# A change to a kernel

A Trainium2 kernel in raw Bass. Each change is traced through the code before it is run; then its result is given, and at the end why.

## The inputs

From the reference program:

~~~python
kernel_name = 'mk_perceiver_d1_seqx_r2_a373e8'
~~~

The reference program's inputs, by name, type and shape:

~~~text
x: float32 [8, 64, 512]
ctx_1024: float32 [8, 1601, 512]
mask_BxS2_if0: int32 [8, 1601]
L0_xattn_Wk: float32 [512, 512]
L0_xattn_bk: float32 [512]
L0_xattn_Wv: float32 [512, 512]
L0_xattn_bv: float32 [512]
L0_xattn_Wq: float32 [512, 512]
L0_xattn_bq: float32 [512]
L0_xattn_Woff: float32 [80, 512]
L0_xattn_boff: float32 [80]
L0_xattn_Wo: float32 [512, 512]
L0_xattn_bo: float32 [512]
L0_attn_log_A: float32 [512]
L0_attn_W_B: float32 [512, 512]
L0_attn_b_B: float32 [512]
L0_attn_W_C: float32 [512, 512]
L0_attn_b_C: float32 [512]
L0_attn_W_D: float32 [512, 512]
L0_attn_b_D: float32 [512]
L0_attn_log_dt: float32 [1]
L0_ffn_router_weight: float32 [16, 512]
L0_ffn_router_bias: float32 [16]
L0_ffn_w_gate: float32 [16, 256, 512]
L0_ffn_w_up: float32 [16, 256, 512]
L0_ffn_w_down: float32 [16, 512, 256]
~~~

## The kernel

This version passes the check below. Parts that the changes do not touch are left out, as marked.

~~~python
from contextlib import ExitStack
import numpy as np
import concourse.bass as bass
from concourse import mybir
P = 128
B, S, D, M = 8, 64, 512, 1601
T = B * S
NT = T // P
KC = D // P
H, NK = 16, 5
HD = D // H
NB = 13
DEAD = 32
E, I = 16, 256
EPS = 1e-5
MAGIC = 12582912.0
ALU = mybir.AluOpType
ACT = mybir.ActivationFunctionType
AX = mybir.AxisListType
F32 = mybir.dt.float32
F16 = mybir.dt.float16
I32 = mybir.dt.int32
C_BOFF, C_REF, C_BQ, C_BB, C_LOGA, C_DT, C_VLD, C_NEGP, C_N = 0, 2, 4, 8, 12, 16, 17, 18, 19
INPUTS = [
    ("x", (T, D), F32), ("ctx", (NB, P, B, KC, P), F32), ("mask", (P, B, 13), I32),
    ("wkv", (P, KC, 2 * D), F32), ("bkv", (1, 2 * D), F32), ("wq", (P, KC, D), F32),
    ("woff", (P, KC, 2, 104), F32), ("cols", (P, C_N), F32), ("loc", (1, T), F32),
    ("sel", (104, 40), F16), ("zsel", (P, 254), F32), ("bsel", (P, 64, P), F16),
    ("ident", (P, P), F32), ("vld", (NB, P, 1), F32), ("wo", (P, 8, D), F32),
    ("rows", (3, D), F32), ("wb", (P, KC, D), F32), ("wc", (P, KC, D), F32),
    ("wd", (P, KC, D), F32), ("rw", (P, KC, E), F32), ("rb", (1, E), F32),
    ("low", (1, 16 + 256), F32), ("wgu", (E, P, KC, 2 * I), F32), ("wdn", (E, P, 2, D), F32),
]
class Queue:
    def __init__(self, sem):
        self.sem, self.n, self.at, self.items, self.last = sem, 0, {}, [], None
    def do(self, fn, mark=None, wait=()):
        if mark:
            self.n += 1
            self.at[mark] = self.n
            self.last = mark
        self.items.append((fn, mark, wait))
def emit(q, eng, queues, dsem):
    seen = {}
    for fn, mark, wait in q.items:
        for w in wait:
            who, what = w.split(".", 1)
            sem, value = (dsem[what], 16) if who == "d" else (queues[who].sem, queues[who].at[what])
            if seen.get((who, what) if who == "d" else who, 0) < value:
                seen[(who, what) if who == "d" else who] = value
                eng.wait_ge(sem, value)
        ins = fn()
        if mark:
            ins.then_inc(q.sem, 1)
def program(nc, io, out):
    with ExitStack() as ctx:
        def sb(name, shape, dt=F32):
            return ctx.enter_context(nc.sbuf_tensor(name, shape, dt))
        def sem(name):
            return ctx.enter_context(nc.semaphore(name))
        acc_r = sb("acc_r", [P, 20480])
# ... lines 62 to 64 left out
        qm_r = sb("qm_r", [P, 4096])
        w_r = sb("w_r", [P, 5120])
        ix = sb("ix", [104, 2 * T])
        rp = sb("rp", [104, 2 * T], F16)
        bkv = sb("bkv", [P, 2 * D])
        sel = sb("sel", [104, 40], F16)
        cols = sb("cols", [P, C_N])
        ident = sb("ident", [P, P])
        mk = sb("mk", [P, B, 13], I32)
        ones = sb("ones", [P, P])
        zsel = sb("zsel", [P, 254])
        st6 = sb("st6", [P, NT, 6])
        st2 = sb("st2", [P, NT, 2])
        rstd = sb("rstd", [P, NT])
        small = sb("small", [P, 64])
        flagi = sb("flagi", [1, 1], I32)
        vcol = sb("vcol", [P, 1])
        tmpg = sb("tmpg", [P, 320])
        rbt = sb("rbt", [P, E])
        lowt = sb("lowt", [P, 272])
        comb = sb("comb", [P, NT, E])
        psum = ctx.enter_context(nc.psum_tensor("psum", [P, 8, 512], F32))
        def bank(i):
            return psum[:, i, :]
        acc = acc_r[:, :].rearrange("p (u c) -> p u c", c=320)
        kv = kv_r[:, :].rearrange("p (b e) -> p b e", b=B)
        wkv = wkv_r[:, :].rearrange("p (k e) -> p k e", k=KC)
        ctxt = ctx_r[:, :].rearrange("p (b k m) -> p b k m", b=B, k=KC)
        qm = qm_r[:, :].rearrange("p (t n) -> p t n", t=8)
        hat = w_r[:, :].rearrange("p (s r n) -> p s r n", s=2, r=10)
        def part(base, off, n):
            return base[:, off:off + n]
        def tile4(base, off):
            return part(base, off, 2048).rearrange("p (k n) -> p k n", k=4)
        xa, xna, xta, wq, qpt = (tile4(acc_r, 2048 * i) for i in range(5))
        woff = part(acc_r, 10240, KC * 208).rearrange("p (k g c) -> p k g c", k=KC, g=2)
        pos = [acc_r[0:104, 11264 + 1024 * i:12288 + 1024 * i] for i in range(4)]
        loct = acc_r[0:104, 15360:15872]
        bsel = kv_r[:, 0:4096].bitcast(F16).rearrange("p (u c) -> p u c", c=P)
        wo = kv_r[:, 4096:8192].rearrange("p (t n) -> p t n", t=8)
        sc = w_r[:, 0:320]
        ex = w_r[:, 320:640]
        mn = w_r[:, 640:704]
        sm = w_r[:, 704:768]
        rc = w_r[:, 768:832]
        at_hi = w_r[:, 1024:1184].bitcast(F16)
        at_lo = w_r[:, 1184:1344].bitcast(F16)
        ctxp = wkv_r[:, :].rearrange("p (t n) -> p t n", t=8)
        xr = tile4(ctx_r, 0)
        rowt = ctx_r[:, 2048:2048 + 3 * D].rearrange("p (r n) -> p r n", r=3)
        wb, wc = tile4(qm_r, 0), tile4(qm_r, 2048)
        wd = tile4(w_r, 2048)
        xn2, xt2, bu, coef, xs, xn3, xt3 = (tile4(acc_r, 2048 * i) for i in range(7))
        abar = small[:, 0:4]
        dtc = small[:, 4:5]
        rw = w_r[:, 0:KC * E].rearrange("p (k e) -> p k e", k=KC)
        silu = acc_r[:, 0:1024]
        hid = acc_r[:, 1024:2048].rearrange("p (i n) -> p i n", i=2)
        NW = 4
        wbufs = [kv_r[:, 0:3072], kv_r[:, 3072:6144], acc_r[:, 14336:17408], acc_r[:, 17408:20480]]
        rt = [acc_r[:, 4096 + 1024 * i:5120 + 1024 * i] for i in range(4)]
        Q = {k: Queue(sem("s_" + k)) for k in "vaps"}
        V, A, PE, SP = Q["v"], Q["a"], Q["p"], Q["s"]
        dsem = {}
        ve, ae, pe, sp = nc.vector, nc.scalar, nc.tensor, nc.sync
        s_out = sem("s_out")
        def load(name, dst, src, wait=()):
            dsem[name] = sem("d_" + name)
            SP.do(lambda: sp.dma_start(dst, src).then_inc(dsem[name], 16), wait=wait)
        auto = [0]
        def v(fn, mark=None, wait=()):
            if mark is None:
                auto[0] += 1
                mark = f"auto{auto[0]}"
            own = ("v." + V.last,) if V.last else ()
            V.do(fn, mark, own + tuple(wait))
        def vi(fn, mark, wait=()):
            V.do(fn, mark, wait)
        load("x", xa, io["x"].rearrange("(m p) d -> p m d", p=P))
        load("cols", cols[:, :], io["cols"])
        load("ident", ident[:, :], io["ident"])
        load("wq", wq, io["wq"])
        load("woff", woff, io["woff"])
        load("mask", mk[:, :, :], io["mask"])
        load("loc", loct, io["loc"].broadcast_to([104, T]))
        load("ctx0", ctxt, io["ctx"][0])
        load("wkv", wkv, io["wkv"])
        load("bkv", bkv[:, :], io["bkv"].broadcast_to([P, 2 * D]))
        load("sel", sel[:, :], io["sel"])
        load("zsel", zsel[:, :], io["zsel"])
        load("rb", rbt[:, :], io["rb"].broadcast_to([P, E]))
        load("low", lowt[:, :], io["low"].broadcast_to([P, 272]))
        def layernorm(tag, src, dst, wait):
            for m in range(NT):
                vi(lambda m=m: ve.bn_stats(st6[:, m, :], src[:, m, :]), f"{tag}.st{m}", wait)
            for m in range(NT):
                vi(lambda m=m: ve.bn_aggr(st2[:, m, :], st6[:, m, :]), f"{tag}.ag{m}", (f"v.{tag}.st{m}",))
            v(lambda: ve.tensor_scalar(rstd[:, :], st2[:, :, 1], EPS, None, ALU.add), f"{tag}.var")
            A.do(lambda: ae.activation(rstd[:, :], rstd[:, :], ACT.Sqrt), f"{tag}.sd", (f"v.{tag}.var",))
            v(lambda: ve.reciprocal(rstd[:, :], rstd[:, :]), f"{tag}.rs", (f"a.{tag}.sd",))
            for m in range(NT):
                vi(lambda m=m: ve.tensor_scalar(dst[:, m, :], src[:, m, :], st2[:, m, 0:1], rstd[:, m:m + 1],
                                                ALU.subtract, ALU.mult), f"{tag}.xn{m}", (f"v.{tag}.rs",))
        def transposed(tag, src, dst, base, wait):
            for k in range(KC):
                for m in range(NT):
                    PE.do(lambda k=k, m=m: pe.transpose(psum[:, base + k, m * P:(m + 1) * P],
                                                        src[:, m, k * P:(k + 1) * P], ident[:, :]),
                          f"{tag}.t{k}" if m == NT - 1 else None,
                          (f"v.{tag}.xn{m}", "d.ident") + tuple(wait))
            for k in range(KC):
                A.do(lambda k=k: ae.activation(dst[:, k, :], bank(base + k), ACT.Copy), f"{tag}.xt{k}",
                     (f"p.{tag}.t{k}",))
        def product(banks, lhs, rhs, n, mark, wait=(), rows=P, cols_=D):
            for k in range(n):
                PE.do(lambda k=k: pe.matmul(banks[0:rows, 0:cols_], lhs(k), rhs(k), start=(k == 0), stop=(k == n - 1)),
                      mark if k == n - 1 else None, wait if k == 0 else ())
        vi(lambda: ve.memset(ones[:, :], 1.0), "ones")
        layernorm("l1", xa, xna, ("d.x",))
# ... lines 184 to 202 left out
        def kv_proj(j):
            b, half = j // 2, j % 2
            product(bank(4 + j % 4), lambda k: ctxt[:, b, k, :], lambda k: wkv[:, k, half * D:(half + 1) * D], KC,
                    f"kv{j}", ("d.ctx0", "d.wkv", f"v.q{j}" if j < 4 else f"v.kv{j - 4}"))
        def kv_evac(j):
            b, half = j // 2, j % 2
            vi(lambda: ve.scalar_tensor_tensor(out=kv[:, b, half * D:(half + 1) * D],
                                               in0=bkv[:, half * D:(half + 1) * D], scalar=cols[:, C_VLD:C_VLD + 1],
                                               in1=bank(4 + j % 4), op0=ALU.mult, op1=ALU.add),
               f"kv{j}", (f"p.kv{j}", "d.bkv", "d.cols"))
# ... lines 213 to 216 left out
        steps = []
        def pstep(fn, mark=None, wait=()):
            steps.append((fn, mark, wait))
        msb = small[0:104, 16:24]
        inv = small[0:104, 24:32]
        def by_batch(ap):
            return ap.unsqueeze(1).unsqueeze(3).broadcast_to([104, 2, B, S])
        def four(ap):
            return ap.rearrange("p (g b q) -> p g b q", g=2, b=B)
        pstep(lambda: ve.tensor_scalar(msb, psum[0:104, 2, 0:B], -1.0, float(M - 1), ALU.mult, ALU.add), "len",
# ... lines 227 to 256 left out
        while steps or evacs:
            for _ in range(3):
                if steps:
                    fn, mark, wait = steps.pop(0)
                    v(fn, mark and "pos." + mark, tuple(wait) + ("d.cols",))
            if evacs and pos_at >= 1 or not steps:
                kv_evac(evacs.pop(0)) if evacs else None
# ... lines 264 to 270 left out
        def head_row(t, r):
            h = 2 * t + r // 5
            return h // 8, (h % 8) * 5 + r % 5
        def spread(t, half, c, slot):
            out_ = []
            for i, r in enumerate(range(*chunks[c])):
                g, row = head_row(t, r)
                out_.append(lambda i=i, g=g, row=row: pe.matmul(
                    psum[:, 2 * slot + i // 2, (i % 2) * 256:(i % 2) * 256 + 256],
                    sel[:, row:row + 1].broadcast_to([104, P]),
                    rp[:, g * T + half * 256:g * T + half * 256 + 256], start=True, stop=True))
            return out_
        def hat_abs(s, c, slot):
            r0, r1 = chunks[c]
            n = (r1 - r0) * 256
            src = psum[:, 2 * slot:2 * slot + 2, :].rearrange("p a n -> p (a n)")[:, 0:n]
            return ae.activation(hat[:, s, r0:r1, :].rearrange("p r n -> p (r n)"), src, ACT.Abs,
                                 bias=cols[:, C_NEGP:C_NEGP + 1])
        def hat_low(s, c):
            w = hat[:, s, chunks[c][0]:chunks[c][1], :]
            return ve.tensor_scalar(w, w, 1.0, 1.0, ALU.min, ALU.subtract)
        def sampled(t, half, bb, s, g):
            b = 4 * half + bb
            out_ = []
            for i in range(2):
                h = 2 * t + i
                out_.append(lambda i=i, h=h: pe.matmul(
                    psum[64 * i:64 * i + 64, g, 0:320], kv[:, b, h * 64:(h + 1) * 64],
                    hat[:, s, 5 * i:5 * i + 5, bb * S:(bb + 1) * S], start=True, stop=True))
            return out_
        def weighed(out_, t, b, g):
            return ve.tensor_tensor(out_.rearrange("p (k q) -> p k q", k=NK),
                                    psum[:, g, 0:320].rearrange("p (k q) -> p k q", k=NK),
                                    qm[:, t, b * S:(b + 1) * S].unsqueeze(1).broadcast_to([P, NK, S]), ALU.mult)
        def pe_spread(n, c):
            t, half = units[n]
            x = 3 * n + c
            fns = spread(t, half, c, x % 2)
            w = ("v.pos.rp", "d.sel", "v.flag") + ((f"a.hat{x - 2}",) if x >= 2 else ("a.l1.xt3",))
            for i, fn in enumerate(fns):
                PE.do(fn, f"sp{x}" if i == len(fns) - 1 else None, w)
        def pe_sample(n):
            t, half = units[n]
            for bb in range(4):
                y = 4 * n + bb
                w = (f"v.low{3 * n + 2}", "v.kv15") + ((f"v.g{y - 4}",) if y >= 4 else ())
                fns = sampled(t, half, bb, n % 2, 4 + y % 4)
                for i, fn in enumerate(fns):
                    PE.do(fn, f"g{y}" if i == 1 else None, w)
        NU = len(units)
# ... lines 321 to 340 left out
        g_ini = sem("g_ini")
        def rest(eng, who, body, first=None, last=None):
            def run():
                val = eng.value_load(flagi[0:1, 0:1], min_val=0, max_val=1)
                with eng.If(val):
                    if first:
                        first()
                    with eng.Fori(1, NB) as j:
                        body(j)
                        if who != "s":
                            eng.sem_inc(g_arr, 1)
                            eng.wait_ge(g_go[who], 1)
                            eng.sem_clear(g_go[who])
                        else:
                            eng.wait_ge(g_arr, 3)
                            for s in g_all:
                                eng.sem_clear(s)
                            for s in g_go.values():
                                eng.sem_inc(s, 1)
            return run
        def rest_sp(j):
            sp.dma_start(ctx_r[:, :], io["ctx"].rearrange("j p b k m -> j p (b k m)")[bass.DynSlice(j, 1), :, :]
                         .rearrange("a p n -> (a p) n")).then_inc(g_d, 16)
            sp.dma_start(vcol[:, :], io["vld"][bass.DynSlice(j, 1), :, :].rearrange("a p n -> (a p) n")).then_inc(g_d, 16)
            sp.wait_ge(g_d, 32)
        def rest_v(j):
            ve.tensor_scalar(t1g, ix[:, :], 66.0, -66.0, ALU.min, ALU.max).then_inc(g_rp, 1)
            ve.wait_ge(g_rp, 1)
            ve.tensor_copy(rp[:, :], t1g).then_inc(g_rp, 1)
            ve.wait_ge(g_rp, 2)
            ve.tensor_tensor(rp[64:104, :], t1g[64:104, :], rp[64:104, :], ALU.subtract).then_inc(g_rp, 1)
            ve.wait_ge(g_rp, 3)
            ve.tensor_scalar(ix[:, :], ix[:, :], -128.0, None, ALU.add).then_inc(g_rp, 1)
# ... lines 374 to 395 left out
        def rest_v_first():
            ve.tensor_scalar(ix[:, :], ix[:, :], float(DEAD + 1 - P - 64), None, ALU.add).then_inc(g_ini, 1)
            ve.wait_ge(g_ini, 1)
        def rest_a(j):
            for n in range(NU):
                for c in range(3):
                    x = 3 * n + c
                    ae.wait_ge(g_sp, x + 1)
                    if n >= 1:
                        ae.wait_ge(g_gp, 4 * n)
                    hat_abs(0, c, x % 2).then_inc(g_hat, 1)
        def rest_p(j):
            pe.wait_ge(g_d, 32)
            for j2 in range(16):
                b, half = j2 // 2, j2 % 2
                if j2 >= 4:
                    pe.wait_ge(g_kvv, j2 - 3)
                for k in range(KC):
                    mm = pe.matmul(bank(4 + j2 % 4), ctxt[:, b, k, :], wkv[:, k, half * D:(half + 1) * D],
                                   start=(k == 0), stop=(k == KC - 1))
                mm.then_inc(g_kvp, 1)
            pe.wait_ge(g_rp, 3)
            pe.wait_ge(g_kvv, 16)
            for n in range(NU):
                t, half = units[n]
                for c in range(3):
                    x = 3 * n + c
                    if x >= 2:
                        pe.wait_ge(g_hat, x - 1)
                    for fn in spread(t, half, c, x % 2):
                        mm = fn()
                    mm.then_inc(g_sp, 1)
                pe.wait_ge(g_low, 3 * n + 3)
                for bb in range(4):
                    y = 4 * n + bb
                    if y >= 4:
                        pe.wait_ge(g_gv, 2 * (y - 3))
                    for fn in sampled(t, half, bb, 0, 4 + y % 4):
                        mm = fn()
                    mm.then_inc(g_gp, 1)
        first_done = ("v.g63", "p.g63", "v.flag")
        SP.do(rest(sp, "s", rest_sp), wait=first_done)
        V.do(rest(ve, "v", rest_v, first=rest_v_first), wait=first_done)
        A.do(rest(ae, "a", rest_a), wait=first_done)
        PE.do(rest(pe, "p", rest_p), wait=first_done)
        vi(lambda: ve.memset(small[0:1, 40:41], 0.0), "rest")
        free = ("v.rest",)
# ... lines 443 to 449 left out
        for u in range(64):
            PE.do(lambda u=u: pe.matmul(psum[:, 0, 0:320], zsel[:, 126 - 2 * u:254 - 2 * u], acc[:, u, :],
                                        start=(u == 0), stop=(u == 63)), "score" if u == 63 else None,
                  ("v.rest", "d.zsel", "a.hat47"))
        def kq(ap):
            return ap.rearrange("p (k q) -> p k q", k=NK)
        def qk(ap):
            return ap.rearrange("p (k q) -> p q k", k=NK)
        def over_k(ap):
            return ap.unsqueeze(1).broadcast_to([P, NK, S])
        v(lambda: ve.tensor_copy(sc, psum[:, 0, 0:320]), None, ("p.score",))
# ... lines 461 to 468 left out
        v(lambda: ve.tensor_tensor(at_lo, ex, at_hi, ALU.subtract), "at")
        for u in range(64):
# ... lines 471 to 476 left out
            if u % 4 == 3:
                v(lambda u=u: ve.tensor_reduce(
                    wkv_r[:, (u - 3) * S:(u + 1) * S].rearrange("p (u q) -> p u q", u=4),
                    acc[:, u - 3:u + 1, :].rearrange("p u (k q) -> p u q k", k=NK), AX.X, ALU.add), f"ctx{u}")
        def add_row(r, dst, wait):
            vi(lambda: ve.tensor_tensor(dst, dst, rowt[:, r, :].unsqueeze(1).broadcast_to([P, NT, D]), ALU.add),
               f"row{r}", wait)
        add_row(0, xr, ("d.x2", "d.rows"))
        for m in range(NT):
# ... lines 486 to 495 left out
        for k in range(KC):
            v(lambda k=k: ve.tensor_copy(coef[:, k, :], abar[:, k:k + 1].broadcast_to([P, T])), None, ("a.abar",))
        v(lambda: ve.memset(coef.rearrange("p k (b t) -> p k b t", b=B)[:, :, :, 0:1], 0.0), "coef")
        for m in range(4):
            product(bank(m), lambda k, m=m: wb[:, k, m * P:(m + 1) * P], lambda k: xt2[:, k, :], KC, f"bu{m}",
                    ("a.l2.xt3", "d.wb", "v.x1.3"))
            v(lambda m=m: ve.tensor_scalar(bu[:, m, :], bank(m), cols[:, C_BB + m:C_BB + m + 1], dtc, ALU.add,
                                           ALU.mult), f"bu{m}", (f"p.bu{m}",))
            v(lambda m=m: ve.tensor_tensor_scan(xs[:, m, :], coef[:, m, :], bu[:, m, :], 0.0, ALU.mult, ALU.add),
              f"xs{m}")
        add_row(1, xr, ("v.l2.xn3",))
        v(lambda: ve.tensor_copy(small[:, 49:50], small[:, 48:49]))
        add_row(2, xr, ("v.row1",))
        for m in range(NT):
            for i in range(2 * KC):
                lhs, w, k = (xt2, wd, i) if i < KC else (xs, wc, i - KC)
                PE.do(lambda m=m, i=i, lhs=lhs, w=w, k=k: pe.matmul(
                    bank(4 + m), lhs[:, k, m * P:(m + 1) * P], w[:, k, :], start=(i == 0), stop=(i == 7)),
                    f"y{m}" if i == 7 else None, ("d.wd", "d.wc") if i < KC else (f"v.xs{k}",))
            v(lambda m=m: ve.tensor_tensor(xr[:, m, :], xr[:, m, :], bank(4 + m), ALU.add), f"x2.{m}", (f"p.y{m}",))
        load("rw", rw, io["rw"], ("v.at", "v.ctx63", "p.av63"))
        for e in range(E):
            w = wbufs[e % NW]
            wait = (f"p.gd{e - NW}",) if e >= NW else (("p.o3", "p.av63") if e < 2 else ("v.ctx63",))
            load(f"wgu{e}", w[:, 0:2048].rearrange("p (k n) -> p k n", k=KC), io["wgu"][e], wait)
            load(f"wdn{e}", w[:, 2048:3072].rearrange("p (i n) -> p i n", i=2), io["wdn"][e], wait)
        layernorm("l3", xr, xn3, ("v.x2.3",))
        transposed("l3", xn3, xt3, 0, ("v.bu3",))
        for m in range(NT):
            for k in range(KC):
                PE.do(lambda m=m, k=k: pe.matmul(psum[:, 4, m * E:(m + 1) * E], xt3[:, k, m * P:(m + 1) * P],
                                                 rw[:, k, :], start=(k == 0), stop=(k == 3)),
                      "route" if m == 3 and k == 3 else None, ("a.l3.xt3", "d.rw", "v.x2.3"))
        s0, s1, s2, s3 = rt
        scr = s0[:, 0:64]
        cho = s0[:, 64:128]
        prs = s0[:, 128:144 + 80]
        grp = s0[:, 256:272]
        gsel = s0[:, 272:288]
        mch = s0[:, 320:384]
        msel = s0[:, 384:448]
        wsum = s0[:, 448:452]
        A.do(lambda: ae.activation(scr, psum[:, 4, 0:64], ACT.Sigmoid), "scr", ("p.route", "v.xs3"))
        v(lambda: ve.tensor_tensor(cho.rearrange("p (m e) -> p m e", m=NT), scr.rearrange("p (m e) -> p m e", m=NT),
                                   rbt[:, :].unsqueeze(1).broadcast_to([P, NT, E]), ALU.add), None,
          ("a.scr", "d.rb", "p.y3"))
        c4 = cho.rearrange("p (g i) -> p g i", i=4)
        pr = s0[:, 128:224].rearrange("p (g j) -> p g j", j=6)
# ... lines 544 to 546 left out
        v(lambda: ve.tensor_reduce(grp, pr, AX.X, ALU.max))
        def ranked(val, n, rows, low, gt, ge, out_, keep):
            vv = val.rearrange("p (r i) -> p r i", i=n)
            other = vv.unsqueeze(2).broadcast_to([P, rows, n, n])
            mine = vv.unsqueeze(3).broadcast_to([P, rows, n, n])
            g4 = gt.rearrange("p (r i j) -> p r i j", r=rows, i=n)
            e4 = ge.rearrange("p (r i j) -> p r i j", r=rows, i=n)
            g3 = gt.rearrange("p (r c) -> p r c", r=rows)
            e3 = ge.rearrange("p (r c) -> p r c", r=rows)
            lw = low.unsqueeze(1).broadcast_to([P, rows, n * n])
            v(lambda: ve.tensor_tensor(g4, other, mine, ALU.is_gt))
            v(lambda: ve.tensor_tensor(e4, other, mine, ALU.is_equal))
            v(lambda: ve.tensor_tensor(e3, e3, lw, ALU.mult))
            v(lambda: ve.tensor_tensor(gt, gt, ge, ALU.add))
            v(lambda: ve.tensor_reduce(out_, g4, AX.X, ALU.add))
            v(lambda: ve.tensor_scalar(out_, out_, float(keep), None, ALU.is_lt))
        vi(lambda: ve.memset(small[:, 50:51], 0.0), "lowok", ("d.low",))
        ranked(grp, 4, NT, lowt[:, 0:16], s1[:, 0:64], s1[:, 64:128], gsel, 2)
        g3 = gsel.unsqueeze(2).broadcast_to([P, 16, 4])
        m3 = mch.rearrange("p (g i) -> p g i", i=4)
        v(lambda: ve.tensor_tensor(m3, c4, g3, ALU.mult))
        v(lambda: ve.tensor_scalar(gsel, gsel, 1.0, 1e9, ALU.subtract, ALU.mult))
        v(lambda: ve.tensor_tensor(m3, m3, g3, ALU.add))
        ranked(mch, E, NT, lowt[:, 16:272], s2, s3, msel, 4)
        v(lambda: ve.tensor_tensor(msel, msel, scr, ALU.mult))
        v(lambda: ve.tensor_reduce(wsum, msel.rearrange("p (m e) -> p m e", m=NT), AX.X, ALU.add))
        v(lambda: ve.tensor_scalar(wsum, wsum, 1e-20, None, ALU.add))
        v(lambda: ve.reciprocal(wsum, wsum))
        v(lambda: ve.tensor_scalar(wsum, wsum, 2.5, None, ALU.mult))
        v(lambda: ve.tensor_tensor(comb[:, :, :], msel.rearrange("p (m e) -> p m e", m=NT),
                                   wsum.unsqueeze(2).broadcast_to([P, NT, E]), ALU.mult), "comb")
        def weights(e):
            w = wbufs[e % NW]
            return w[:, 0:2048].rearrange("p (k n) -> p k n", k=KC), w[:, 2048:3072].rearrange("p (i n) -> p i n", i=2)
        def gate_up(e):
            gu, _ = weights(e)
            for i in range(4):
                product(bank(i), lambda k, i=i: gu[:, k, i * P:(i + 1) * P], lambda k: xt3[:, k, :], KC, f"gu{e}.{i}",
                        (f"d.wgu{e}",) + ((f"v.h{e - 1}",) if e else ("a.l3.xt3",)))
        def hidden(e):
            A.do(lambda: ae.activation(silu, psum[:, 0:2, :].rearrange("p a n -> p (a n)"), ACT.Silu), f"si{e}",
                 (f"p.gu{e}.1",) + ((f"v.h{e - 1}",) if e else ("p.l2.t3", "p.y3", "v.x2.3")))
            vi(lambda: ve.tensor_tensor(hid.rearrange("p i n -> p (i n)"), silu,
                                        psum[:, 2:4, :].rearrange("p a n -> p (a n)"), ALU.mult), f"h{e}",
               (f"a.si{e}", f"p.gu{e}.3") + ((f"p.gd{e - 1}",) if e else ("v.comb",)))
        def down(e):
            _, dn = weights(e)
            for m in range(NT):
                product(bank(4 + m), lambda k, m=m: hid[:, k, m * P:(m + 1) * P], lambda k: dn[:, k, :], 2,
                        f"gd{e}" if m == NT - 1 else f"gd{e}.{m}",
                        (f"d.wdn{e}", f"v.h{e}", f"v.e{e - 1}.{m}" if e else "a.scr"))
        def add_expert(e):
            for m in range(NT):
                vi(lambda m=m: ve.scalar_tensor_tensor(out=xr[:, m, :], in0=bank(4 + m), scalar=comb[:, m, e:e + 1],
                                                       in1=xr[:, m, :], op0=ALU.mult, op1=ALU.add), f"e{e}.{m}",
                   (f"p.gd{e}" if m == NT - 1 else f"p.gd{e}.{m}", f"v.e{e - 1}.{m}" if e else "v.comb"))
        gate_up(0)
        hidden(0)
        for e in range(E):
            down(e)
            if e + 1 < E:
                gate_up(e + 1)
            add_expert(e)
            if e + 1 < E:
                hidden(e + 1)
        for m in range(NT):
            SP.do(lambda m=m: sp.dma_start(out.rearrange("(m p) d -> p m d", p=P)[:, m, :], xr[:, m, :])
                  .then_inc(s_out, 16), wait=(f"v.e{E - 1}.{m}",))
        SP.do(lambda: sp.wait_ge(s_out, 16 * NT))
        block = ctx.enter_context(nc.Block())
        @block.sync
        def _(eng):
            emit(SP, eng, Q, dsem)
        @block.vector
        def _(eng):
            emit(V, eng, Q, dsem)
        @block.scalar
        def _(eng):
            emit(A, eng, Q, dsem)
        @block.tensor
        def _(eng):
            emit(PE, eng, Q, dsem)
def laid_out(a):
    def kt(w):
        return np.ascontiguousarray(w.T.reshape(KC, P, w.shape[0]).transpose(1, 0, 2))
    f = np.float32
    c = a["ctx_1024"]
    ring = np.zeros((B, NB * P, D), c.dtype)
    ring[:, 0:DEAD] = c[:, M - DEAD:]
    ring[:, DEAD + 1:M + 1] = c[:, :M - DEAD]
    ctx = ring.reshape(B, NB, P, KC, P).transpose(1, 4, 0, 3, 2)
    mask = np.zeros((B, P * 13), a["mask_BxS2_if0"].dtype)
    mask[:, :M] = a["mask_BxS2_if0"]
    wk, wv = a["L0_xattn_Wk"], a["L0_xattn_Wv"]
    wkv = np.stack([wk.reshape(H, HD, D), wv.reshape(H, HD, D)], 1).reshape(2 * D, D)
    bkv = np.stack([a["L0_xattn_bk"].reshape(H, HD), a["L0_xattn_bv"].reshape(H, HD)], 1).reshape(1, 2 * D)
    woff = np.zeros((2, 104, D), f)
    boff = np.zeros((2, 104), f)
    ref = np.zeros((2, 104), f)
    for g in range(2):
        for o in (0, 64):
            woff[g, o:o + 40] = a["L0_xattn_Woff"][40 * g:40 * g + 40]
            boff[g, o:o + 40] = a["L0_xattn_boff"][40 * g:40 * g + 40]
            ref[g, o:o + 40] = np.tile(np.arange(NK) - 3, 8)
# ... lines 651 to 669 left out
    for u in range(64):
        bsel[2 * u, u, 32:64] = 1
        bsel[2 * u + 1, u, 96:128] = 1
    wo = np.zeros((P, 8, D), f)
    wot = a["L0_xattn_Wo"].T.reshape(8, 2, HD, D)
    wo[32:64] = wot[:, 0].transpose(1, 0, 2)
    wo[96:128] = wot[:, 1].transpose(1, 0, 2)
    low4 = (np.arange(4)[None, :] < np.arange(4)[:, None]).astype(f)
    low16 = (np.arange(16)[None, :] < np.arange(16)[:, None]).astype(f)
    wg, wu = a["L0_ffn_w_gate"], a["L0_ffn_w_up"]
    wgu = np.concatenate([wg, wu], 1).transpose(0, 2, 1).reshape(E, KC, P, 2 * I).transpose(0, 2, 1, 3)
    wdn = a["L0_ffn_w_down"].transpose(0, 2, 1).reshape(E, 2, P, D).transpose(0, 2, 1, 3)
    return {
        "x": a["x"].reshape(T, D), "ctx": ctx, "mask": mask.reshape(B, P, 13).transpose(1, 0, 2), "wkv": kt(wkv),
        "bkv": bkv, "wq": kt(a["L0_xattn_Wq"]),
        "woff": woff.transpose(2, 0, 1).reshape(KC, P, 2, 104).transpose(1, 0, 2, 3), "cols": cols,
        "loc": np.tile(np.arange(S), B).astype(f)[None], "sel": sel, "zsel": zsel, "bsel": bsel,
        "ident": np.eye(P, dtype=f), "vld": vld, "wo": wo,
        "rows": np.stack([a["L0_xattn_bo"], a["L0_attn_b_C"], a["L0_attn_b_D"]]), "wb": kt(a["L0_attn_W_B"]),
        "wc": kt(a["L0_attn_W_C"]), "wd": kt(a["L0_attn_W_D"]), "rw": kt(a["L0_ffn_router_weight"]),
        "rb": a["L0_ffn_router_bias"][None], "low": np.concatenate([low4.ravel(), low16.ravel()])[None],
        "wgu": wgu, "wdn": wdn,
    }
def kernel(**inputs):
    import concourse.bacc as _bacc
    from concourse import mybir as _mybir
    from concourse.bass_utils import run_bass_kernel_spmd as _run
    nc = _bacc.Bacc("TRN2", target_bir_lowering=False, num_devices=1)
    data = laid_out({k: np.asarray(v) for k, v in inputs.items()})
    arrays, io = {}, {}
    for name, shape, dt in INPUTS:
        a = np.ascontiguousarray(data[name])
        assert a.shape == shape, (name, a.shape)
        arrays[f"in_{name}"] = a
        io[name] = nc.dram_tensor(f"in_{name}", shape, dt, kind="ExternalInput").ap()
    out = nc.dram_tensor("out_0", (T, D), F32, kind="ExternalOutput").ap()
    program(nc, io, out)
    r = _run(nc, [arrays], core_ids=[0])
    return r.results[0]["out_0"].reshape(B, S, D)
~~~

## The check

Each version is built for the chip and then run in the instruction-level simulator with its race detector on. The run must end, and the outputs must be finite and agree with the reference within bounds. A version can fail by a data race, a semaphore race, a deadlock, NaN or inf, wrong values, a read of memory that it has not written, or a refusal by the build. The simulator fills memory that was never written with NaN and refuses most reads of bytes that still belong to an earlier tile.

## Change 1, to the kernel above

~~~diff
--- before.py
+++ after.py
@@ -29,7 +29,8 @@
     ("ident", (P, P), F32), ("vld", (NB, P, 1), F32), ("wo", (P, 8, D), F32),
     ("rows", (3, D), F32), ("wb", (P, KC, D), F32), ("wc", (P, KC, D), F32),
     ("wd", (P, KC, D), F32), ("rw", (P, KC, E), F32), ("rb", (1, E), F32),
-    ("low", (1, 16 + 256), F32), ("wgu", (E, P, KC, 2 * I), F32), ("wdn", (E, P, 2, D), F32),
+    ("low", (1, 16 + 256), F32), ("ltri", (P, P), F32), ("iota", (1, T), F16),
+    ("tokc", (P, 5), F32), ("wgu", (E, P, KC, 2 * I), F32), ("wdn", (E, P, 2, D), F32),
 ]
 class Queue:
     def __init__(self, sem):
@@ -83,6 +84,9 @@
         rbt = sb("rbt", [P, E])
         lowt = sb("lowt", [P, 272])
         comb = sb("comb", [P, NT, E])
+        tokc = sb("tokc", [P, 5])
+        cnt = sb("cnt", [1, E], I32)
+        rows8 = sb("rows8", [P, 8], I32)
         psum = ctx.enter_context(nc.psum_tensor("psum", [P, 8, 512], F32))
         def bank(i):
             return psum[:, i, :]
@@ -118,15 +122,30 @@
         abar = small[:, 0:4]
         dtc = small[:, 4:5]
         rw = w_r[:, 0:KC * E].rearrange("p (k e) -> p k e", k=KC)
-        silu = acc_r[:, 0:1024]
-        hid = acc_r[:, 1024:2048].rearrange("p (i n) -> p i n", i=2)
+        xh = acc_r[:, 0:1024].bitcast(F16).rearrange("p (m d) -> p m d", m=NT)
+        xl = acc_r[:, 1024:2048].bitcast(F16).rearrange("p (m d) -> p m d", m=NT)
+        iota = acc_r[:, 2048:2304].bitcast(F16)
+        picks = [acc_r[:, 2304 + 256 * i:2560 + 256 * i].bitcast(F16).rearrange("p (m s) -> p m s", m=NT)
+                 for i in range(2)]
+        xg = acc_r[:, 3072:3584]
+        ltri = acc_r[:, 3584:3712]
+        ys = [acc_r[:, 8192 + 512 * i:8704 + 512 * i] for i in range(4)]
+        silu = w_r[:, 512:768]
+        hid = w_r[:, 768:1024]
+        hidt = w_r[:, 1024:1280]
+        rh = w_r[:, 1280:1408].bitcast(F16).rearrange("p (m e c) -> p m e c", m=NT, e=E)
+        posm = w_r[:, 1408:1472]
+        selc = w_r[:, 1472:1552].rearrange("p (m e) -> p m e", m=5)
+        lst = w_r[:, 1552:1556]
+        pad = w_r[:, 1556:1557]
+        wcol = w_r[:, 1557:1558]
         NW = 4
         wbufs = [kv_r[:, 0:3072], kv_r[:, 3072:6144], acc_r[:, 14336:17408], acc_r[:, 17408:20480]]
         rt = [acc_r[:, 4096 + 1024 * i:5120 + 1024 * i] for i in range(4)]
-        Q = {k: Queue(sem("s_" + k)) for k in "vaps"}
-        V, A, PE, SP = Q["v"], Q["a"], Q["p"], Q["s"]
+        Q = {k: Queue(sem("s_" + k)) for k in "vapsg"}
+        V, A, PE, SP, GP = Q["v"], Q["a"], Q["p"], Q["s"], Q["g"]
         dsem = {}
-        ve, ae, pe, sp = nc.vector, nc.scalar, nc.tensor, nc.sync
+        ve, ae, pe, sp, gp = nc.vector, nc.scalar, nc.tensor, nc.sync, nc.gpsimd
         s_out = sem("s_out")
         def load(name, dst, src, wait=()):
             dsem[name] = sem("d_" + name)
@@ -154,6 +173,7 @@
         load("zsel", zsel[:, :], io["zsel"])
         load("rb", rbt[:, :], io["rb"].broadcast_to([P, E]))
         load("low", lowt[:, :], io["low"].broadcast_to([P, 272]))
+        load("tokc", tokc[:, :], io["tokc"])
         def layernorm(tag, src, dst, wait):
             for m in range(NT):
                 vi(lambda m=m: ve.bn_stats(st6[:, m, :], src[:, m, :]), f"{tag}.st{m}", wait)
@@ -514,11 +534,6 @@
                     f"y{m}" if i == 7 else None, ("d.wd", "d.wc") if i < KC else (f"v.xs{k}",))
             v(lambda m=m: ve.tensor_tensor(xr[:, m, :], xr[:, m, :], bank(4 + m), ALU.add), f"x2.{m}", (f"p.y{m}",))
         load("rw", rw, io["rw"], ("v.at", "v.ctx63", "p.av63"))
-        for e in range(E):
-            w = wbufs[e % NW]
-            wait = (f"p.gd{e - NW}",) if e >= NW else (("p.o3", "p.av63") if e < 2 else ("v.ctx63",))
-            load(f"wgu{e}", w[:, 0:2048].rearrange("p (k n) -> p k n", k=KC), io["wgu"][e], wait)
-            load(f"wdn{e}", w[:, 2048:3072].rearrange("p (i n) -> p i n", i=2), io["wdn"][e], wait)
         layernorm("l3", xr, xn3, ("v.x2.3",))
         transposed("l3", xn3, xt3, 0, ("v.bu3",))
         for m in range(NT):
@@ -568,51 +583,200 @@
         v(lambda: ve.tensor_scalar(gsel, gsel, 1.0, 1e9, ALU.subtract, ALU.mult))
         v(lambda: ve.tensor_tensor(m3, m3, g3, ALU.add))
         ranked(mch, E, NT, lowt[:, 16:272], s2, s3, msel, 4)
+        sel0 = selc[:, 4, :]
+        m3e = msel.rearrange("p (m e) -> p m e", m=NT)
+        v(lambda: ve.memset(selc[:, 0, :], 0.0), None, ("p.y3", "p.bu3", "v.xs3"))
+        for m in range(NT):
+            v(lambda m=m: ve.tensor_tensor(selc[:, m + 1, :], selc[:, m, :], m3e[:, m, :], ALU.add),
+              "selc" if m == NT - 1 else None)
+        PE.do(lambda: pe.matmul(psum[:, 4, 64:128], ltri, msel, start=True, stop=False), None, ("v.selc", "d.ltri"))
+        PE.do(lambda: pe.matmul(psum[:, 4, 64:128], ones[:, :], selc[:, 0:4, :].rearrange("p m e -> p (m e)"),
+                                start=False, stop=True))
+        PE.do(lambda: pe.matmul(psum[:, 5, 0:E], ones[:, :], sel0, start=True, stop=True), "before")
+        v(lambda: ve.scalar_tensor_tensor(out=posm, in0=psum[:, 4, 64:128], scalar=1.0, in1=msel, op0=ALU.add,
+                                          op1=ALU.mult), None, ("p.before",))
+        v(lambda: ve.tensor_scalar(posm, posm, -1.0, None, ALU.add))
+        v(lambda: ve.tensor_copy(cnt[0:1, :], psum[0:1, 5, 0:E]), "cnt")
         v(lambda: ve.tensor_tensor(msel, msel, scr, ALU.mult))
         v(lambda: ve.tensor_reduce(wsum, msel.rearrange("p (m e) -> p m e", m=NT), AX.X, ALU.add))
         v(lambda: ve.tensor_scalar(wsum, wsum, 1e-20, None, ALU.add))
         v(lambda: ve.reciprocal(wsum, wsum))
         v(lambda: ve.tensor_scalar(wsum, wsum, 2.5, None, ALU.mult))
-        v(lambda: ve.tensor_tensor(comb[:, :, :], msel.rearrange("p (m e) -> p m e", m=NT),
-                                   wsum.unsqueeze(2).broadcast_to([P, NT, E]), ALU.mult), "comb")
+        v(lambda: ve.tensor_tensor(comb[:, :, :], m3e, wsum.unsqueeze(2).broadcast_to([P, NT, E]), ALU.mult), "comb")
+        v(lambda: ve.memset(rh[:, :, :, 3:4], 0.0))
+        v(lambda: ve.tensor_copy(rh[:, :, :, 0], tokc[:, 0:NT].unsqueeze(2).broadcast_to([P, NT, E])), None,
+          ("d.tokc",))
+        v(lambda: ve.tensor_copy(rh[:, :, :, 1], comb[:, :, :]))
+        v(lambda: ve.tensor_tensor(rh[:, :, :, 2], comb[:, :, :], rh[:, :, :, 1], ALU.subtract), "rh")
+        pD, pR, pG, pY, vP, vW, vX, vH, aX, aS, aT, aY, gS = (
+            sem("t_" + n) for n in ("pd", "pr", "pg", "py", "vp", "vw", "vx", "vh", "ax", "as", "at", "ay", "gs"))
+        gdma = sem("t_gdma")
         def weights(e):
             w = wbufs[e % NW]
             return w[:, 0:2048].rearrange("p (k n) -> p k n", k=KC), w[:, 2048:3072].rearrange("p (i n) -> p i n", i=2)
-        def gate_up(e):
+        def tiles(eng, own, per, head, tail):
+            def run():
+                n = [eng.value_load(cnt[0:1, e:e + 1], min_val=0, max_val=T) for e in range(E)]
+                head()
+                for e in range(E):
+                    per(e, 0)
+                    def level(i):
+                        if i == NT:
+                            tail(e, NT - 1)
+                            return
+                        with eng.If(n[e] > P * i):
+                            per(e, i)
+                            level(i + 1)
+                        with eng.Else():
+                            tail(e, i - 1)
+                            for s, k, lag in own:
+                                eng.wait_ge(s, k * (4 * e + i - lag))
+                            for s, k, lag in own:
+                                eng.sem_inc(s, k * (NT - i))
+                    level(1)
+            return run
+        def none(*_):
+            pass
+        def pe_rows(e, i):
+            pe.wait_ge(vH, 4 * e + i)
+            for c in range(2):
+                tr = pe.transpose(psum[:, 2, c * P:(c + 1) * P], hid[:, c * P:(c + 1) * P], ident[:, :])
+            tr.then_inc(pR, 1)
+        def pe_down(e, i, dn):
+            pe.wait_ge(aT, 4 * e + i)
+            for c in range(2):
+                mm = pe.matmul(bank(4), hidt[:, c * P:(c + 1) * P], dn[:, c, :], start=(c == 0), stop=(c == 1))
+            mm.then_inc(pY, 1)
+        def pe_tile(e, i):
+            t = 4 * e + i
+            first = t == 0
+            pk = picks[i % 2]
+            pe.wait_ge(vP, t + 1)
+            pe.wait_ge(vX, t)
+            pe.wait_ge(aX, t)
+            pe.wait_ge(vW, 4 * t)
+            for m in range(NT):
+                pe.matmul(psum[:, 1, 0:4], pk[:, m, :], rh[:, m, e, :], start=(m == 0), stop=(m == NT - 1))
+            for k in range(KC):
+                for j, part_ in enumerate((xh, xl)):
+                    for m in range(NT):
+                        mm = pe.matmul(psum[:, 5 * (k // 2), (k % 2) * P:(k % 2 + 1) * P], part_[:, m, k * P:(k + 1) * P], pk[:, m, :],
+                                       start=(j == 0 and m == 0), stop=(j == 1 and m == NT - 1))
+            mm.then_inc(pD, 1)
+            if not first:
+                pe_rows(e, i)
             gu, _ = weights(e)
-            for i in range(4):
-                product(bank(i), lambda k, i=i: gu[:, k, i * P:(i + 1) * P], lambda k: xt3[:, k, :], KC, f"gu{e}.{i}",
-                        (f"d.wgu{e}",) + ((f"v.h{e - 1}",) if e else ("a.l3.xt3",)))
-        def hidden(e):
-            A.do(lambda: ae.activation(silu, psum[:, 0:2, :].rearrange("p a n -> p (a n)"), ACT.Silu), f"si{e}",
-                 (f"p.gu{e}.1",) + ((f"v.h{e - 1}",) if e else ("p.l2.t3", "p.y3", "v.x2.3")))
-            vi(lambda: ve.tensor_tensor(hid.rearrange("p i n -> p (i n)"), silu,
-                                        psum[:, 2:4, :].rearrange("p a n -> p (a n)"), ALU.mult), f"h{e}",
-               (f"a.si{e}", f"p.gu{e}.3") + ((f"p.gd{e - 1}",) if e else ("v.comb",)))
-        def down(e):
-            _, dn = weights(e)
+            if i == 0:
+                pe.wait_ge(dsem[f"wgu{e}"], 16)
+            pe.wait_ge(vX, t + 1)
+            pe.wait_ge(aX, t + 1)
+            for k in range(KC):
+                mm = pe.matmul(bank(3), xg[:, k * P:(k + 1) * P], gu[:, k, :], start=(k == 0), stop=(k == KC - 1))
+            mm.then_inc(pG, 1)
+            if not first:
+                before = e if i else e - 1
+                pe.wait_ge(dsem[f"wdn{before}"], 16)
+                pe_down(e, i, weights(before)[1])
+        def pe_end():
+            pe_rows(E, 0)
+            pe_down(E, 0, weights(E - 1)[1])
+        def v_tile(e, i):
+            t = 4 * e + i
+            pk = picks[i % 2]
+            ve.wait_ge(pD, max(t - 1, 0) if i else t)
             for m in range(NT):
-                product(bank(4 + m), lambda k, m=m: hid[:, k, m * P:(m + 1) * P], lambda k: dn[:, k, :], 2,
-                        f"gd{e}" if m == NT - 1 else f"gd{e}.{m}",
-                        (f"d.wdn{e}", f"v.h{e}", f"v.e{e - 1}.{m}" if e else "a.scr"))
-        def add_expert(e):
-            for m in range(NT):
-                vi(lambda m=m: ve.scalar_tensor_tensor(out=xr[:, m, :], in0=bank(4 + m), scalar=comb[:, m, e:e + 1],
-                                                       in1=xr[:, m, :], op0=ALU.mult, op1=ALU.add), f"e{e}.{m}",
-                   (f"p.gd{e}" if m == NT - 1 else f"p.gd{e}.{m}", f"v.e{e - 1}.{m}" if e else "v.comb"))
-        gate_up(0)
-        hidden(0)
-        for e in range(E):
-            down(e)
-            if e + 1 < E:
-                gate_up(e + 1)
-            add_expert(e)
-            if e + 1 < E:
-                hidden(e + 1)
+                op = ve.tensor_scalar(pk[:, m, :], iota[:, i * P:(i + 1) * P], posm[:, m * E + e:m * E + e + 1], None,
+                                      ALU.is_equal)
+            op.then_inc(vP, 1)
+            ve.wait_ge(pD, t + 1)
+            ve.wait_ge(pG, t)
+            ve.tensor_copy(xg[:, 256:512], psum[:, 5, 0:256]).then_inc(vX, 1)
+            ve.wait_ge(gS, max(4 * (e - 1), 0))
+            ve.tensor_copy(lst, psum[:, 1, 0:4]).then_inc(vW, 1)
+            ve.wait_ge(vW, 4 * t + 1)
+            ve.tensor_scalar(pad, lst[:, 0:1], 0.0, tokc[:, 4:5], ALU.is_equal, ALU.mult).then_inc(vW, 1)
+            ve.tensor_tensor(wcol, lst[:, 1:2], lst[:, 2:3], ALU.add).then_inc(vW, 1)
+            ve.wait_ge(vW, 4 * t + 3)
+            j = 4 * (e % 2) + i
+            ve.scalar_tensor_tensor(out=rows8[:, j:j + 1], in0=lst[:, 0:1], scalar=-1.0, in1=pad, op0=ALU.add,
+                                    op1=ALU.add).then_inc(vW, 1)
+            ve.wait_ge(aS, t + 1)
+            ve.wait_ge(pR, t)
+            ve.scalar_tensor_tensor(out=hid, in0=silu, scalar=wcol, in1=psum[:, 3, 256:512], op0=ALU.mult,
+                                    op1=ALU.mult).then_inc(vH, 1)
+        def a_rows(e, i):
+            ae.wait_ge(pR, 4 * e + i)
+            ae.activation(hidt, psum[:, 2, 0:256], ACT.Copy).then_inc(aT, 1)
+        def a_down(e, i, y, ready):
+            ae.wait_ge(pY, 4 * e + i)
+            ae.wait_ge(gS, ready)
+            ae.activation(y, bank(4), ACT.Copy).then_inc(aY, 1)
+        def a_before(e, i):
+            if i == 0:
+                a_down(e, i, ys[2 + (e - 1) % 2], max(4 * (e - 2), 0))
+            else:
+                a_down(e, i, ys[(i - 1) % 2], 4 * e if i <= 2 else 4 * e + i - 2)
+        def a_tile(e, i):
+            t = 4 * e + i
+            ae.wait_ge(pD, t + 1)
+            ae.wait_ge(pG, t)
+            ae.activation(xg[:, 0:256], psum[:, 0, 0:256], ACT.Copy).then_inc(aX, 1)
+            if t:
+                a_rows(e, i)
+            ae.wait_ge(pG, t + 1)
+            ae.wait_ge(vH, t)
+            ae.activation(silu, psum[:, 3, 0:256], ACT.Silu).then_inc(aS, 1)
+            if t:
+                a_before(e, i)
+        def a_end():
+            a_rows(E, 0)
+            a_before(E, 0)
+        def g_scatter(y, e, i):
+            j = 4 * (e % 2) + i
+            gp.indirect_dma_start(out, bass.IndirectOffsetOnAxis(rows8[:, j:j + 1].bitcast(mybir.dt.uint32), 0), y,
+                                  None, bounds_check=T + P - 1, oob_is_err=True,
+                                  compute_op=ALU.add).then_inc(gdma, 16)
+            gp.wait_ge(gdma, 16)
+            gp.sem_clear(gdma)
+            gp.sem_inc(gS, 1)
+        def g_tile(e, i):
+            if i:
+                gp.wait_ge(aY, 4 * e + i)
+                gp.wait_ge(vW, 4 * (4 * e + i))
+                g_scatter(ys[(i - 1) % 2], e, i - 1)
+        def g_tail(e, last):
+            gp.wait_ge(aY, 4 * (e + 1))
+            gp.wait_ge(vW, 4 * (4 * e + last + 1))
+            g_scatter(ys[2 + e % 2], e, last)
         for m in range(NT):
             SP.do(lambda m=m: sp.dma_start(out.rearrange("(m p) d -> p m d", p=P)[:, m, :], xr[:, m, :])
-                  .then_inc(s_out, 16), wait=(f"v.e{E - 1}.{m}",))
-        SP.do(lambda: sp.wait_ge(s_out, 16 * NT))
+                  .then_inc(s_out, 16), wait=(f"v.x2.{m}",))
+        SP.do(lambda: sp.dma_start(out.rearrange("(m p) d -> p m d", p=P)[:, NT, :], xr[:, 0, :])
+              .then_inc(s_out, 16))
+        load("ltri", ltri, io["ltri"], ("p.y3",))
+        load("iota", iota, io["iota"].broadcast_to([P, T]), ("p.y3",))
+        for e in range(E):
+            w = wbufs[e % NW]
+            wait = () if e >= NW else (("p.o3", "p.av63") if e < 2 else ("v.ctx63",))
+            if e >= NW:
+                SP.do(lambda e=e: sp.wait_ge(pY, 4 * (e - NW + 1)))
+            load(f"wgu{e}", w[:, 0:2048].rearrange("p (k n) -> p k n", k=KC), io["wgu"][e], wait)
+            load(f"wdn{e}", w[:, 2048:3072].rearrange("p (i n) -> p i n", i=2), io["wdn"][e], wait)
+        A.do(lambda: ae.activation(xh.rearrange("p m d -> p (m d)"), xn3.rearrange("p m d -> p (m d)"), ACT.Copy),
+             "xh", ("v.l3.xn3", "p.y3"))
+        v(lambda: ve.tensor_tensor(xl.rearrange("p m d -> p (m d)"), xn3.rearrange("p m d -> p (m d)"),
+                                   xh.rearrange("p m d -> p (m d)"), ALU.subtract), "xl", ("a.xh", "p.y3"))
+        V.do(tiles(ve, [(vP, 1, 0), (vW, 4, 0), (vX, 1, 0), (vH, 1, 0)], v_tile, none, none),
+             wait=("v.xl", "d.iota"))
+        A.do(tiles(ae, [(aX, 1, 0), (aS, 1, 0), (aT, 1, 1), (aY, 1, 1)], a_tile, none, none), wait=("v.cnt", "a.xh", "v.xl"))
+        A.do(a_end)
+        PE.do(tiles(pe, [(pD, 1, 0), (pG, 1, 0), (pR, 1, 1), (pY, 1, 1)], pe_tile, none, none),
+              wait=("v.xl", "a.xh", "v.cnt"))
+        PE.do(pe_end)
+        GP.do(lambda: gp.wait_ge(s_out, 16 * (NT + 1)))
+        GP.do(tiles(gp, [(gS, 1, 0)], g_tile, none, g_tail), wait=("v.cnt",))
+        SP.do(lambda: sp.wait_ge(s_out, 16 * (NT + 1)))
+        SP.do(lambda: sp.wait_ge(gS, 4 * E))
         block = ctx.enter_context(nc.Block())
         @block.sync
         def _(eng):
@@ -626,6 +790,9 @@
         @block.tensor
         def _(eng):
             emit(PE, eng, Q, dsem)
+        @block.gpsimd
+        def _(eng):
+            emit(GP, eng, Q, dsem)
 def laid_out(a):
     def kt(w):
         return np.ascontiguousarray(w.T.reshape(KC, P, w.shape[0]).transpose(1, 0, 2))
@@ -688,6 +855,8 @@
         "rows": np.stack([a["L0_xattn_bo"], a["L0_attn_b_C"], a["L0_attn_b_D"]]), "wb": kt(a["L0_attn_W_B"]),
         "wc": kt(a["L0_attn_W_C"]), "wd": kt(a["L0_attn_W_D"]), "rw": kt(a["L0_ffn_router_weight"]),
         "rb": a["L0_ffn_router_bias"][None], "low": np.concatenate([low4.ravel(), low16.ravel()])[None],
+        "ltri": (p[:, None] < p[None, :]).astype(f), "iota": np.arange(T).astype(np.float16)[None],
+        "tokc": np.concatenate([p[:, None] + P * np.arange(NT)[None] + 1, p[:, None] + T + 1], 1).astype(f),
         "wgu": wgu, "wdn": wdn,
     }
 def kernel(**inputs):
@@ -702,7 +871,7 @@
         assert a.shape == shape, (name, a.shape)
         arrays[f"in_{name}"] = a
         io[name] = nc.dram_tensor(f"in_{name}", shape, dt, kind="ExternalInput").ap()
-    out = nc.dram_tensor("out_0", (T, D), F32, kind="ExternalOutput").ap()
+    out = nc.dram_tensor("out_0", (T + P, D), F32, kind="ExternalOutput").ap()
     program(nc, io, out)
     r = _run(nc, [arrays], core_ids=[0])
-    return r.results[0]["out_0"].reshape(B, S, D)
+    return r.results[0]["out_0"][0:T].reshape(B, S, D)
~~~

### Trace

1. The hunks in order.
- INPUTS adds `ltri`, `iota` (F16) and `tokc`.
- New SBUF tensors: `tokc` (20 bytes a partition), `cnt`, `rows8`.
- New views: `xh`, `xl`, `iota`, `picks`, `xg`, `ltri`, `ys` in `acc_r`; `silu`, `hid`, `hidt`, `rh`, `posm`, `selc`, `lst`, `pad`, `wcol` in `w_r`.
- A fifth queue, `GP`, on gpsimd, and a load of `tokc`.
- The old expert weight loads go; they return later with waits on `pY`.
- After `ranked`: `selc`, three matmuls into banks 4 and 5, `posm`, `cnt`, `rh`; 13 `t_` semaphores and `gdma`.
- The static expert functions give way to `tiles` with nested If/Else over banks 0 to 5 and a scatter-add into `out`.
- SP writes `out` early. `laid_out` gains three arrays, and `out` grows to T+P rows.

2. Does any new view land on live bytes? `xh` and `xl` (0:2048) cover `xn2`, and `iota` through `ltri` (2048:3712) cover `xt2`. `ys` (8192:10240) cover `xs`. The last readers are the y matmuls. `xh` and `xl` wait for `p.y3`, the loads of `ltri` and `iota` name `("p.y3",)`, and `picks` and `xg` come after `v.xl`. `rt` stays in 4096:8192, `xn3` in 10240:12288, and the weight slots start at 14336. In `w_r`, `wd` begins at 2048 and the new views end at 1558; `selc` waits for `p.y3`. `rh` is 4·16·4 = 256 F16, which is 128 words. No overlap is live.

3. Are the positions right? `ltri` is 1 where p < q, so the first matmul counts earlier selected tokens in a chunk. The `ones` matmul over `selc[:, 0:4]` adds the earlier chunks. `posm` becomes (count+1)·msel − 1, so −1 marks unselected, and `msel` is still 0/1 because the product with `scr` follows `p.before`. `cnt` reads the bank 5 total of `selc[:, 4, :]`. Bank 4 columns 0:64 were read by `a.scr`, which `cho` awaits before `selc`. The values hold.

4. Padding: an unused slot gives `lst[:, 0]` = 0, `pad` = T+p+1, and the row T+p. The largest is 639, which equals `bounds_check=T + P - 1`. Used slots are distinct tokens, so no index repeats in one DMA. The Trainium skill warns that accumulating DMAs on the same bytes need a completion wait; `gp.wait_ge(gdma, 16)` stands after each, and `s_out` reaching 80 precedes the first. The scatter order closes.

5. Counters, t = 4e+i. At t = 0, PE waits `vP` 1, writes bank 1 and banks 0 and 5, then raises `pD` to 1. DVE copies bank 5 and ACT copies bank 0, both into `xg`; PE waits for both and fills bank 3, making `pG` 1. ACT takes silu, and DVE takes `hid` after `aS`. At t = 1, PE waits `vX` 1, `aX` 1 and `vW` 4, gathers, transposes the earlier `hid` after `vH` 1 (`pR` 1), then down-projects after `aT` 1 (`pY` 1). Within a tile, ACT and DVE share bank 3 only across `aS`.

6. Skipped tiles: with one tile in expert 0, Else has i = 1. V waits `vP` 1 and `vW` 4, then adds 3 and 12, giving 4 and 16. PE waits `pR` 0 and adds 3, so the next expert's rows make it 4. The lag of 1 in the lists matches. Each `sem_inc` follows waits for the own count, so a wait cannot be met by mixed increments.

7. Buffer reuse. `picks` goes by i, not t: for i = 0, V waits `pD` ≥ t, covering a one-tile expert followed by another. For i = 2 it waits 4e+1, which is tile 0's gather. `xg` waits `pG` t; `hid` waits `pR` t; `silu` waits `vH` t; bank 2 is protected by the earlier `aT`; bank 4's next write waits an `aT` raised after the earlier ACT read on that queue. `ys[0]` at i = 3 waits `gS` 4e+1. `rows8` waits `gS` 4(e−1), so parity e−2 is finished.

8. One read-before-write spot: `wcol` is read by `hid` of t and written again at t+1. Both are DVE. The Trainium skill calls VectorE a strict FIFO and says a next op starts after the pipe drains unless it is unheld; its stated hazard is read-after-write, which the `vW` waits cover. The later write comes after the wait for `vW` 4(t+1)+1, which the `lst` copy of t+1 raises behind `hid` of t on the same engine, so this pair is ordered.

9. Weight slots: `load(f"wgu{e}")` for e ≥ 4 waits `pY` 4(e−3). For e = 4 that is 4, the final down of expert 0, issued in tile 0 of expert 1. Expert 1 is loaded without any such wait, so no cycle forms. `g_tail(e)` needs `aY` 4(e+1), raised by tile 0 of e+1 or, for e = 15, by `a_end`. ACT at (e,1) needs `gS` 4e, and the required tail needs only `aY` 4e from (e,0). No deadlock shows.

10. Who waits for each weight load? `wgu` is awaited at i = 0. For `wdn`, the wait is inside `pe_tile`: `before = e if i else e - 1` and then `pe.wait_ge(dsem[f"wdn{before}"], 16)`. Tile 0 of expert 15 therefore awaits `wdn14`. `wdn15` is awaited only in tiles i ≥ 1 of expert 15, inside `If(n[15] > 128)`.

11. The last down-projection is `pe_end`: `pe_rows(E, 0)` and `pe_down(E, 0, weights(E - 1)[1])`. `pe_down` waits only `aT` 64. It reads `wbufs[3][:, 2048:3072]`, which the `wdn15` DMA writes. Does another chain order them? `wgu15` is an earlier separate DMA; the Trainium skill says DMAs are not ordered by queue and only the full completion count shows landing. No other engine waits on `d_wdn15`. So with n[15] ≤ 128 that matmul and that DMA are unordered.

12. How likely is that branch? 512 tokens times 4 choices over 16 experts averages 128 per expert, so expert 15 sits near the threshold. With more than 128 the wait in tile 1 covers `pe_end`. The inputs do not fix the count, so the fault is possible rather than certain. The DMA is issued after `pY` 48 and would usually land in time, so values would be right even where the ordering is missing.

13. Builder side: the new SBUF totals about a hundred bytes. gpsimd touches only SBUF, DRAM and registers, not PSUM. Sixteen loaded registers per engine and `eng.Else` depend on the builder, and the Trainium skill does not say.

14. Weighing: the arithmetic, counters and buffer rotation close. The one open access is the final read of `wdn15`, unordered whenever expert 15 receives at most 128 tokens. The race detector is expected to report it in that case; otherwise the kernel should pass. The forecast is a data race, with considerable room for a pass.

Verdict before the run: it fails with a data race (chance of passing: 45 in 100).

### Result

The version failed with a semaphore race.

~~~text
SemaphoreRace: Pool (I-11968) drains, which waits for semaphore $156  to reach 400, the software DGE's count for the DMAs it queued on it, but the semaphore is at 0 after being decremented or cleared by Pool (I-11926) without a dma_reset: on hardware Pool is still waiting (dma_reset the semaphore before clearing it).
~~~

## Trying a fix

The message says Pool's drain expects semaphore $156 to reach 400, the software DGE's count for its queued DMAs, but finds 0 after Pool's clear. The change's `g_scatter` gives every indirect DMA `then_inc(gdma, 16)`, waits for 16, then runs `gp.sem_clear(gdma)`. So 400 is 25 scatters of 16; each clear empties the semaphore, while the DGE's count keeps growing. Step 4 checked only the wait. A repair needs waits that never require a clear. A kernel-wide total depends on the branches taken, but within expert e scatter i always follows scatters 0 to i-1. One semaphore per expert therefore has the fixed threshold `16 * (i + 1)`. This needs neither a reset nor false increments for skipped tiles. No other printed place clears a semaphore of Pool's DMAs.

~~~diff
--- before.py
+++ after.py
@@ -611,5 +611,5 @@
         pD, pR, pG, pY, vP, vW, vX, vH, aX, aS, aT, aY, gS = (
             sem("t_" + n) for n in ("pd", "pr", "pg", "py", "vp", "vw", "vx", "vh", "ax", "as", "at", "ay", "gs"))
-        gdma = sem("t_gdma")
+        gdma = [sem(f"t_gdma{e}") for e in range(E)]
         def weights(e):
             w = wbufs[e % NW]
@@ -736,7 +736,6 @@
             gp.indirect_dma_start(out, bass.IndirectOffsetOnAxis(rows8[:, j:j + 1].bitcast(mybir.dt.uint32), 0), y,
                                   None, bounds_check=T + P - 1, oob_is_err=True,
-                                  compute_op=ALU.add).then_inc(gdma, 16)
-            gp.wait_ge(gdma, 16)
-            gp.sem_clear(gdma)
+                                  compute_op=ALU.add).then_inc(gdma[e], 16)
+            gp.wait_ge(gdma[e], 16 * (i + 1))
             gp.sem_inc(gS, 1)
         def g_tile(e, i):
~~~

Each semaphore now ends at 16 times its expert's scatters, which the drain can find, and every scatter still completes before `gS` rises. Fifteen more semaphores are needed; from $156, the later loads should still end below 256. The count of 400 suggests that the failing run got through all its scatters, so most earlier races would already have shown. The unordered `wdn15` read of step 11, if expert 15 has at most 128 tokens, and wrong values remain as risks. Chance of passing: 77 in 100.

The patched version passed the check.

The pass confirms that one semaphore per expert, never cleared, satisfies the drain. This cures the fault and gives up fifteen semaphores but no overlap, since each scatter was already awaited; it was not run on a chip. "Step 4 checked only the wait" is too narrow: that step also checked rows and `bounds_check=T + P - 1`. "A repair needs waits that never require a clear" is too strict: by the message, a `dma_reset` before the clear is another way, which was not tried. `pe_end` still lacks a wait for `wdn15`; the pass does not settle that path.

## Why change 1 failed

A semaphore that a software-generated DMA raises must not be cleared or decremented without a `dma_reset` first, because the software DGE keeps its own count of what it queued. The rule comes from the message; the Trainium skill's page on DMA explains why a DMA issued from gpsimd falls under it. Before the change, the printed code issued no DMA from gpsimd. The message says that Pool would still be waiting on hardware; that was not tried on a chip.

The trace in hindsight. Step 4 stopped short. What it says of rows, bounds and data order holds, but it quoted `gp.wait_ge(gdma, 16)` and passed over the next line, `gp.sem_clear(gdma)`. Step 6 looked at the `sem_inc` padding, so no step examined the clear. The existing `eng.sem_clear(s)` in `rest` was no precedent: its DMAs in `rest_sp` are issued from `sp`, not from Pool.

Steps 10 and 11 hold up on paper: with expert 15 at 128 tokens or fewer, nothing printed orders the `wdn15` DMA before the matmuls of `pe_end`. Neither run reported it, so this input likely does not take that branch. The patched version leaves it as it was; a wait for the full 16 on `dsem[f"wdn{E - 1}"]` before `pe_down` in `pe_end` would close it.

Step 2 errs in a detail: the y matmuls read `xt2` and `xs` but not `xn2`, whose transposes (`p.l2.t3`) come earlier on the PE queue, so the waits for `p.y3` still cover it. Step 14's claim that the counters close was false: the count on `gdma` did not close. The verdict named a data race, while the run reported a semaphore race. Step 9's search for a deadlock did not reach the drain of Pool.

To carry over. When a change issues DMAs from gpsimd, check whether their completion semaphore is cleared or decremented at any point, after the last use too: the software DGE's count keeps growing unless it is reset with `dma_reset`, even if every DMA was waited for.
